# A change to a kernel

A Trainium2 kernel in raw Bass. Each change is traced through the code before it is run; then its result is given, and at the end why.

## The inputs

From the reference program:

~~~python
kernel_name = 'mk_adaln_d2_jaxref_r8_675e15'
~~~

The reference program's inputs, by name, type and shape:

~~~text
L0_attn_x: float32 [32, 256, 128]
L0_attn_Wq: float32 [128, 128]
L0_attn_Wk: float32 [128, 128]
L0_attn_Wv: float32 [128, 128]
L0_attn_Wbeta: float32 [64, 128]
L0_attn_bbeta: float32 [64]
L0_attn_Wmix: float32 [64, 128]
L0_attn_bmix: float32 [64]
L0_attn_Wout: float32 [128, 128]
L0_attn_bout: float32 [128]
L0_attn_ln_g: float32 [128]
L0_attn_ln_b: float32 [128]
L0_ffn_w_gate: float32 [352, 128]
L0_ffn_w_up: float32 [352, 128]
L0_ffn_w_down: float32 [128, 352]
L0_c: float32 [32, 128]
L0_wmod: float32 [128, 768]
L1_attn_ln1_w: float32 [128]
L1_attn_ln1_b: float32 [128]
L1_attn_ln2_w: float32 [128]
L1_attn_ln2_b: float32 [128]
L1_attn_time_decay: float32 [128]
L1_attn_time_first: float32 [128]
L1_attn_time_mix_k: float32 [1, 1, 128]
L1_attn_time_mix_v: float32 [1, 1, 128]
L1_attn_time_mix_r: float32 [1, 1, 128]
L1_attn_w_key: float32 [128, 128]
L1_attn_w_value: float32 [128, 128]
L1_attn_w_recept: float32 [128, 128]
L1_attn_w_output: float32 [128, 128]
L1_attn_f_time_mix_k: float32 [1, 1, 128]
L1_attn_f_time_mix_r: float32 [1, 1, 128]
L1_attn_f_w_key: float32 [128, 512]
L1_attn_f_w_recept: float32 [128, 128]
L1_attn_f_w_value: float32 [512, 128]
L1_ffn_w_gate: float32 [352, 128]
L1_ffn_w_up: float32 [352, 128]
L1_ffn_w_down: float32 [128, 352]
L1_c: float32 [32, 128]
L1_wmod: float32 [128, 768]
~~~

## The kernel

This version passes the check below. Parts that the changes do not touch are left out, as marked.

~~~python
import numpy as np
import concourse.bass as bass
from concourse import mybir
from contextlib import ExitStack
F32 = mybir.dt.float32
U32 = mybir.dt.uint32
NO_SIGN = 0x7FFFFFFF
ALU = mybir.AluOpType
ACT = mybir.ActivationFunctionType
AX = mybir.AxisListType
P = 128
H = 128
NB, T = 32, 256
SEQ = 2
TOK = SEQ * T
NT = TOK // P
PAIRS = NB // SEQ
NH, D, M = 32, 4, 2
I_FF = 352
BLK = 16
F4 = 512
KC = [(0, 128), (128, 128), (256, 96)]
LN_EPS = 1e-5
DEN_EPS = 1e-6
BMIN, BMAX = 0.85, 0.9995
EPS_INIT = -1e30
GUARD = 0.25
SCALE_MIN = 1e-12
MAGIC = float(2 ** 22)
MAGIC_LOW = float(1 + 2.0 ** -21)
TIE_DOWN = float(1 - 2.0 ** -24)
R0 = ["g", "b", "c1", "s", "gb"]
R1 = ["ga", "c1", "s", "gb"]
def shape_constants():
    row = np.arange(P)
    h, d = row // D, row % D
    ident = np.eye(P, dtype=np.float32)
    sel_num = (h[:, None] == np.arange(NH)[None, :]).astype(np.float32)
    zero = np.zeros_like(sel_num)
# ... lines 40 to 45 left out
    cos = np.tile(np.cos(freqs), (1, SEQ)).astype(np.float32)
    sin = np.tile(sign * np.sin(freqs), (1, SEQ)).astype(np.float32)
    parts = dict(ident=ident, sel_num=sel_num, sel_den0=sel_den[0], sel_den1=sel_den[1],
                 spread0=spread[0], spread1=spread[1], cos=cos, sin=sin)
    at, out = {}, []
# ... lines 51 to 56 left out
CONST_AT, CONST = shape_constants()
VECS = ["L1_attn_ln1_w", "L1_attn_ln1_b", "L1_attn_ln2_w", "L1_attn_ln2_b", "L1_attn_time_decay",
        "L1_attn_time_first", "L1_attn_time_mix_k", "L1_attn_time_mix_v", "L1_attn_time_mix_r",
        "L1_attn_f_time_mix_k", "L1_attn_f_time_mix_r"]
LOADED = 16 * 68
POOL_SETUP = 7
ACT_SILU, ACT_DECAY, ACT_MOD, ACT_WT = 2, 3, 11, 21
PE_MOD, PE_WT = 1, 2
DVE_SILU, DVE_WQ, DVE_ROWS, DVE_ALL = 4, 40, 65, 73
class Chain:
    def __init__(self, eng, sem, per_turn, turn, start=0):
        self.eng, self.sem, self.per, self.turn, self.n = eng, sem, per_turn, turn, start
    def __call__(self, ins):
        self.n += 1
        ins.then_inc(self.sem, 1)
        self.eng.wait_ge(self.sem, self.turn * self.per + self.n)
    def done(self):
        assert self.n == self.per, (self.n, self.per)
def after(eng, sem, turn, per_turn=1, nth=None):
    eng.wait_ge(sem, turn * per_turn + (per_turn if nth is None else nth))
def before(eng, sem, turn, per_turn=1):
    if isinstance(turn, int) and turn == 0:
        return
    eng.wait_ge(sem, turn * per_turn)
def build(nc, a, scratch, out):
    ctx = ExitStack()
    with ctx:
        def sb(name, shape):
            return ctx.enter_context(nc.sbuf_tensor(name, shape, F32))
        def sem(name):
            return ctx.enter_context(nc.semaphore(name))
        const = sb("const", [P, CONST.shape[1]])
        def cst(k):
            return const[:, CONST_AT[k][0]:CONST_AT[k][1]]
        ident = cst("ident")
        ones_row = sb("ones_row", [1, P])
        minus_half = sb("minus_half", [P, NT])
# ... lines 94 to 144 left out
        def part(rows, n):
            at[0] += n
            return flat[0:rows, at[0] - n:at[0]]
# ... lines 148 to 160 left out
        th = [sb(f"th{l}", [P, 2, I_FF]) for l in range(2)]
        hid = [sb(f"hid{l}", [P, NT, I_FF]) for l in range(2)]
        hidcol = [sb(f"hidcol{l}", [P, 3, TOK]) for l in range(2)]
        xs = [sb(f"xs{n}", [P, SEQ, T + 1]) for n in range(2)]
# ... lines 165 to 179 left out
        ps = [ctx.enter_context(nc.psum_tensor(f"ps{l}", [P, 4, 512], F32)) for l in range(2)]
# ... lines 181 to 188 left out
        LNS = ["a0", "z0", "f0", "a1", "b1", "c1", "f1"]
# ... lines 190 to 223 left out
        s_hch = [sem(f"chain_hidden{l}") for l in range(2)]
        s_hq = [sem(f"hidden_q{l}") for l in range(2)]
        s_hqT = [sem(f"hidden_qT{l}") for l in range(2)]
        s_hqc = [sem(f"hidden_q_copied{l}") for l in range(2)]
        s_down = [sem(f"down_mm{l}") for l in range(2)]
        s_dch = [sem(f"chain_down{l}") for l in range(2)]
        s_x24 = [sem("x2"), sem("x4")]
        s_kvr, s_thr = sem("kvr_mm"), sem("r_tanh")
        s_wch, s_wexp_in, s_wexp, s_wy = sem("chain_wkv"), sem("wkv_exponents"), sem("wkv_exps"), sem("wkv_y")
# ... lines 233 to 238 left out
        def bc(ap, n):
            return ap.unsqueeze(2).to_broadcast([P, SEQ, n, H])
        def by_seq(t):
            return t.rearrange("p (s t) h -> p s t h", s=SEQ)
        block = ctx.enter_context(nc.Block())
        def do(step, pair, *more):
            if not isinstance(pair, int) or 0 <= pair < PAIRS:
                step(pair, *more)
        def turns(eng, body):
            for n in range(3):
                body(n)
            with eng.Fori(3, PAIRS) as n:
                body(n)
            for n in range(PAIRS, PAIRS + 2):
                body(n)
        @block.sync
        def _(sp):
            n = [0]
            def load(dst, src):
                sp.dma_start(dst, src, allow_slow_non_contiguous=True).then_inc(s_load, 16)
                n[0] += 16
# ... lines 260 to 266 left out
            for l in range(2):
                for g, w in enumerate(("w_gate", "w_up")):
                    for c, (r0, rn) in enumerate(KC):
                        load(wraw[0:rn, l, g, c, :], a[f"L{l}_ffn_{w}"][r0:r0 + rn, :])
                load(wraw_d[:, l, :], a[f"L{l}_ffn_w_down"])
            for k, w in enumerate(("WqT", "WqT", "WkT", "WkT")):
                if k % 2 == 0:
                    load(wqk[:, k, :], a[w])
# ... lines 275 to 293 left out
            load(bout[:, :], a["L0_attn_bout"].unsqueeze(0))
            for n_, v in enumerate(VECS):
                load(vec[:, n_:n_ + 1], a[v].unsqueeze(1))
            for n_, w in enumerate(("w_key", "w_value", "w_recept")):
                load(w_kvr[:, n_, :], a[f"L1_attn_{w}"])
            load(w_o[:, :], a["L1_attn_w_output"])
# ... lines 300 to 306 left out
            def load_x(i):
                    if not (isinstance(i, int) and i == 0):
                        before(sp, s_xres, i)
                        before(sp, s_norm["a0"], i)
                    sp.dma_start(xin[:, :, :], x_v[i, :, :, :] if isinstance(i, int) else x_v[bass.ds(i, 1), :, :, :].squeeze(0)).then_inc(s_x, 16)
                    before(sp, s_x24[0], i)
                    rows(sp, 0, i)
            def load_rows1(j):
                before(sp, s_x24[1], j)
                rows(sp, 1, j)
            def body(n):
                do(load_x, n)
                do(load_rows1, n - 1)
            def rows(sp, l, i):
                lo, n_ = (0, len(R0)) if l == 0 else (len(R0) * H, len(R1))
                r = scratch.rearrange("(i s) n -> i s n", s=SEQ)
                r = r[i, :, :] if isinstance(i, int) else r[bass.ds(i, 1), :, :].squeeze(0)
                src = r[:, lo:lo + n_ * H].partition_broadcast(P)
                sp.dma_start(brow[l].rearrange("p s r h -> p s (r h)"), src).then_inc(s_brow[l], 16)
# ... lines 326 to 328 left out
        def _(pool):
            g = nc.gpsimd
            n = [0]
            def setup(ins):
                n[0] += 1
                ins.then_inc(s_set_pool, 1)
            g.memset(wraw[:, :, :, :, :], 0.0).then_inc(s_zero, 1)
            g.memset(minus_half[:, :], -0.5).then_inc(s_set_pool, 1)
            g.memset(ones_row[:, :], 1.0).then_inc(s_set_pool, 1)
            g.memset(beta[:, :, :], 0.0).then_inc(s_set_pool, 1)
            for n_ in range(2):
                g.memset(xs[n_][:, :, :], 0.0).then_inc(s_set_pool, 1)
            g.memset(epst[:, :, :], EPS_INIT).then_inc(s_set_pool, 1)
            g.memset(ab[:, :, :, :], 0.0).then_inc(s_set_pool, 1)
            assert POOL_SETUP == 7
            pool.wait_ge(s_set_pool, POOL_SETUP)
            def power(ln, l, i):
                after(pool, s_var[ln], i)
                g.tensor_tensor(rstd[l][:, :], var[l][:, :], minus_half[:, :], ALU.pow).then_inc(s_rstd[ln], 1)
            def power_a0(i):
                power("a0", 0, i)
            def power_z0(i):
                power("z0", 0, i)
            def power_f0(i):
                power("f0", 0, i)
            def power_a1(j):
                power("a1", 1, j)
            def power_b1(j):
                power("b1", 1, j)
            def power_c1(j):
                power("c1", 1, j)
            def power_f1(j):
                power("f1", 1, j)
            def resid(i):
                pool.wait_ge(s_x, 16 * i + 16)
                pool.wait_ge(s_brow[0], 16 * i + 16)
                before(pool, s_x1, i)
                g.tensor_tensor(by_seq(xres[:, :, :]), by_seq(xin[:, :, :]),
                                bc(brow[0][:, :, 1, :], NT // SEQ), ALU.add).then_inc(s_xres, 1)
            def square(j):
                for c in range(F4 // P):
                    after(pool, s_fkr, j, 4, c + 1)
                    g.tensor_tensor(fkr[:, c, :], fkr[:, c, :], fkr[:, c, :], ALU.mult).then_inc(s_fk2, 1)
            def body(n):
                do(power_a0, n)
                do(power_f1, n - 2)
                do(resid, n)
                do(power_a1, n - 1)
                do(power_z0, n)
                do(power_b1, n - 1)
                do(power_f0, n)
                do(power_c1, n - 1)
                do(square, n - 1)
            turns(pool, body)
        @block.scalar
        def _(act):
            s = nc.scalar
            n = [0]
            def setup(ins):
                n[0] += 1
                ins.then_inc(s_set_act, 1)
                act.wait_ge(s_set_act, n[0])
            act.wait_ge(s_load, LOADED)
            for l in range(2):
                setup(s.activation(rope[:, 0, l * NB:(l + 1) * NB], cT[:, l, :], ACT.Tanh, scale=0.5))
            assert n[0] == ACT_SILU
            setup(s.activation(neg_w[:, :], vec[:, 4:5], ACT.Exp))
            assert n[0] == ACT_DECAY
            act.wait_ge(s_set_pe, PE_MOD)
            for l in range(2):
                setup(s.activation(mod_rows[:, l, 0:384], ps[l][0:NB, 0, 0:384], ACT.Copy))
                setup(s.activation(mod_rows[:, l, 384:768], ps[l][0:NB, 1, 0:384], ACT.Copy))
                setup(s.activation(mod_cols[:, l, 0, :], ps[l][:, 2, 0:NB], ACT.Copy))
                setup(s.activation(mod_cols[:, l, 1, :], ps[l][:, 2, NB:2 * NB], ACT.Identity, bias=1.0))
            assert n[0] == ACT_MOD
            act.wait_ge(s_set_pe, PE_WT)
            for l in range(2):
                for g in range(2):
                    setup(s.activation(wguT[:, l, g, :], ps[l][:, g, 0:I_FF], ACT.Copy))
                for c, (r0, rn) in enumerate(KC):
                    setup(s.activation(wdT[0:rn, l, c, :], ps[l][0:rn, 2, c * P:(c + 1) * P], ACT.Copy))
            assert n[0] == ACT_WT
            def a1(i):
                after(act, s_normT["a0"], i)
                modulate(0, i)
            def c1(j):
                after(act, s_normT["a1"], j)
                modulate(1, j)
            def modulate(l, i):
                before(act, s_z if l == 0 else s_xm_mm, i)
                for q in range(SEQ):
                    k = i * SEQ + q
                    cols = slice(k, k + 1) if isinstance(i, int) else bass.ds(k, 1)
                    s.activation(hcol[l][:, q * T:(q + 1) * T], ps[l][:, 0, q * T:(q + 1) * T], ACT.Identity,
                                 bias=mod_cols[:, l, 0, cols], scale=mod_cols[:, l, 1, cols]).then_inc(s_hcol[l], 1)
            def a2(i):
                after(act, s_roped, i)
                s.activation(eqk[:, :, :], qk[:, :, :], ACT.Relu, scale=-1.0).then_inc(s_nexp, 1)
                after(act, s_nexp, i)
                s.activation(eqk[:, :, :], eqk[:, :, :], ACT.Exp, scale=-1.0).then_inc(s_expqk, 1)
            def a3(i):
                after(act, s_bm_mm, i)
                before(act, s_qs, i, M)
                before(act, s_share, i)
                for m in range(M):
                    s.activation(beta[:, m, :].rearrange("p (s t) -> p s t", s=SEQ)[:, :, 1:T],
                                 ps[0][:, m, :].rearrange("p (s t) -> p s t", s=SEQ)[:, :, 1:T],
                                 ACT.Tanh, bias=bbeta[:, m:m + 1], scale=0.5).then_inc(s_bm_th, 1)
                s.activation(mixp[:, :], ps[0][:, 2, 0:T], ACT.Tanh, bias=bmix[:, 2:3], scale=0.5).then_inc(s_bm_th, 1)
            def a3s(i):
                after(act, s_bm_th, i, 3)
                bt = beta.rearrange("p m (s t) -> p (m s) t", s=SEQ)[:, :, 1:T]
                s.activation(bt, bt, ACT.Copy, bias=0.5, scale=0.5).then_inc(s_bsg, 1)
                s.activation(mixp[:, :], mixp[:, :], ACT.Copy, bias=0.5, scale=0.5).then_inc(s_bsg, 1)
            def keep_x2(j):
                after(act, s_x24[0], j)
                before(act, s_x24[1], j)
                s.activation(x3[:, :, :], x2[:, :, :], ACT.Copy).then_inc(s_keep, 1)
            def a5(i):
                after(act, s_share_mm, i)
                before(act, s_y, i)
                s.activation(share_c.rearrange("p m (s t) -> p s m t", s=SEQ),
                             ps[0][:, 2:4, :].rearrange("p s (m t) -> p s m t", m=M), ACT.Copy).then_inc(s_share_c, 1)
            def b2(l, i):
                after(act, s_fqT[l], i)
                before(act, s_gu[l], i, NT)
                s.activation(hqcol[l][:, :], ps[l][:, 0, :], ACT.Copy).then_inc(s_fqc[l], 1)
            def b3(l, i, t):
                after(act, s_gu[l], i, NT, t + 1)
                if t >= 2:
                    after(act, s_hid[l], i, NT, t - 1)
                else:
                    before(act, s_hid[l], i, NT)
                s.activation(th[l][:, t % 2, :], ps[l][:, 2 * (t % 2), 0:I_FF], ACT.Tanh, scale=0.5).then_inc(s_th[l], 1)
            def b1(l, i):
                after(act, s_xn[l], i)
                s.activation(xmag[l][:, :], hq[l].rearrange("p t h -> p (t h)"), ACT.Abs, scale=MAGIC).then_inc(s_xmag[l], 1)
            def b4(l, i, k):
                after(act, s_hn[l], i, 2, k + 1)
                n = NT * I_FF // 2
                s.activation(hmag[:, k * n:(k + 1) * n], hid[l].rearrange("p t h -> p (t h)")[:, k * n:(k + 1) * n],
                             ACT.Abs, scale=MAGIC).then_inc(s_hmag[l], 1)
            def b5(l, i):
                for c, (r0, rn) in enumerate(KC):
                    after(act, s_hqT[l], i, 3, c + 1)
                    if c == 0:
                        before(act, s_down[l], i)
                    s.activation(hidcol[l][0:rn, c, :], ps[l][0:rn, c, :], ACT.Copy).then_inc(s_hqc[l], 1)
            def c2(j):
                after(act, s_normT["b1"], j)
                before(act, s_kvr, j)
                s.activation(xs[0][:, :, 1:T + 1], ps[1][:, 2, :].rearrange("p (s t) -> p s t", s=SEQ), ACT.Identity,
                             bias=vec[:, 1:2], scale=vec[:, 0:1]).then_inc(s_xs[0], 1)
            def c3(j):
                after(act, s_kvr, j)
                before(act, s_wy, j)
                s.activation(thr[:, :], ps[1][:, 2, :], ACT.Tanh, scale=0.5).then_inc(s_thr, 1)
            def c4(j):
                after(act, s_wexp_in, j)
                for k, (sign, bias) in enumerate(((-1.0, 0.0), (-1.0, less[:, 1:2]), (1.0, 0.0), (1.0, less[:, 0:1]))):
                    ins = s.activation(ex[:, k, :], wa[:, :], ACT.Relu, bias=bias, scale=sign)
                ins.then_inc(s_wrel, 1)
                after(act, s_wrel, j)
                s.activation(ex[:, 2:4, :], ex[:, 2:4, :], ACT.Exp, scale=-1.0).then_inc(s_wexp, 1)
                s.activation(ex[:, 0:2, :], ex[:, 0:2, :], ACT.Exp, scale=-1.0).then_inc(s_wexp, 1)
            def c5(j):
                after(act, s_xm_mm, j)
                before(act, s_x3, j)
                s.activation(xm[:, :, :], ps[1][:, 0, :].rearrange("p (t h) -> p t h", h=H), ACT.Copy).then_inc(s_xm, 1)
            def c5n(j):
                after(act, s_normT["c1"], j)
                before(act, s_fr_mm, j)
                s.activation(xs[1][:, :, 1:T + 1], ps[1][:, 1, :].rearrange("p (s t) -> p s t", s=SEQ), ACT.Identity,
                             bias=vec[:, 3:4], scale=vec[:, 2:3]).then_inc(s_xs[1], 1)
                after(act, s_xs[1], j)
                before(act, s_fk_mm, j, 4)
                s.activation(xk[:, :].rearrange("p (s t) -> p s t", s=SEQ), xs[1][:, :, 0:T], ACT.Identity,
                             scale=omix[:, 3:4]).then_inc(s_lxf, 1)
            def c6(j):
                for c in range(F4 // P):
                    after(act, s_fk_mm, j, 4, c + 1)
                    if c == 0:
                        before(act, s_vk_mm, j)
                    s.activation(fkr[:, c, :], ps[1][:, 2 + c % 2, :], ACT.Relu).then_inc(s_fkr, 1)
                after(act, s_fr_mm, j)
                before(act, s_x3, j)
                s.activation(fth[:, :, :], ps[1][:, 0, :].rearrange("p (t h) -> p t h", h=H), ACT.Tanh, scale=0.5).then_inc(s_fth, 1)
            def layer(step, l):
                return lambda pair, *more: step(l, pair, *more)
            def body(n):
                do(a1, n)
                do(layer(b1, 1), n - 2)
                do(a2, n)
                do(layer(b2, 1), n - 2)
                do(layer(b3, 1), n - 2, 0)
                do(layer(b3, 1), n - 2, 1)
                do(layer(b3, 1), n - 2, 2)
                do(layer(b3, 1), n - 2, 3)
                do(a3, n)
                do(a3s, n)
                do(layer(b4, 1), n - 2, 0)
                do(layer(b4, 1), n - 2, 1)
                do(a5, n)
                do(layer(b5, 1), n - 2)
                do(c1, n - 1)
                do(store, n - 2)
                do(keep_x2, n - 1)
                do(layer(b1, 0), n)
                do(c2, n - 1)
                do(layer(b2, 0), n)
                do(layer(b3, 0), n, 0)
                do(layer(b3, 0), n, 1)
                do(c3, n - 1)
                do(c4, n - 1)
                do(layer(b3, 0), n, 2)
                do(layer(b3, 0), n, 3)
                do(layer(b4, 0), n, 0)
                do(c5, n - 1)
                do(layer(b4, 0), n, 1)
                do(c5n, n - 1)
                do(layer(b5, 0), n)
                do(c6, n - 1)
            def store(j):
                after(act, s_x24[1], j)
                dst = out_v[j, :, :, :] if isinstance(j, int) else out_v[bass.ds(j, 1), :, :, :].squeeze(0)
                act.dma_start(dst, x4[:, :, :]).then_inc(s_out, 16)
            turns(act, body)
        @block.tensor
        def _(pe):
            t_ = nc.tensor
            n = [0]
            def setup(ins):
                n[0] += 1
                ins.then_inc(s_set_pe, 1)
            pe.wait_ge(s_const, 16)
            pe.wait_ge(s_set_dve, DVE_SILU)
            for l in range(2):
                for k in range(2):
                    t_.matmul(ps[l][0:NB, k, 0:384], cT[:, l, :], wmod[:, l, k * 384:(k + 1) * 384], start=True, stop=True)
                for k in range(2):
                    last = t_.matmul(ps[l][:, 2, k * NB:(k + 1) * NB], wmod[:, l, k * H:(k + 1) * H], cT[:, l, :],
                                     start=True, stop=True)
            setup(last)
            assert n[0] == PE_MOD
            pe.wait_ge(s_set_act, ACT_MOD)
            pe.wait_ge(s_set_dve, DVE_WQ)
            for l in range(2):
                for g in range(2):
                    for c, (r0, rn) in enumerate(KC):
                        t_.transpose(ps[l][:, g, r0:r0 + rn], wraw[0:rn, l, g, c, :], ident[0:rn, 0:rn])
                for c, (r0, rn) in enumerate(KC):
                    last = t_.transpose(ps[l][0:rn, 2, c * P:(c + 1) * P], wraw_d[:, l, r0:r0 + rn], ident)
            setup(last)
            assert n[0] == PE_WT
            pe.wait_ge(s_set_act, ACT_WT)
            pe.wait_ge(s_set_dve, DVE_ALL)
            pe.wait_ge(s_set_pool, POOL_SETUP)
            def turn(src, dst, out_sem):
                for t in range(NT):
                    last = t_.transpose(dst[:, t * P:(t + 1) * P], src[:, t, :], ident)
                last.then_inc(out_sem, 1)
            def a1(i):
                after(pe, s_norm["a0"], i)
                before(pe, s_x24[0], i)
                turn(norm[0], ps[0][:, 0, :], s_normT["a0"])
            def a2(i):
                after(pe, s_hcol[0], i, SEQ)
                for k in range(4):
                    last = t_.matmul(ps[0][:, k, :], wqk[:, k, :], hcol[0][:, :], start=True, stop=True)
                last.then_inc(s_qk_mm, 1)
            def a3(i):
                after(pe, s_rope_mul, i)
                for c in range(D):
                    last = t_.matmul(ps[0][:, c, :], wv_rep[:, c, :], hcol[0][:, :], start=True, stop=True)
                last.then_inc(s_v_mm, 1)
            def a3b(i):
                after(pe, s_outer, i)
                for m in range(M):
                    t_.matmul(ps[0][:, m, :], wb_rep[:, m, :], hcol[0][:, :], start=True, stop=True)
                for q in range(SEQ):
                    last = t_.matmul(ps[0][q * 64:(q + 1) * 64, 2, 0:T], wmix_d[:, :], hcol[0][:, q * T:(q + 1) * T],
                                     start=True, stop=True)
                last.then_inc(s_bm_mm, 1)
            def a4(i, m):
                after(pe, s_bm_th, i, 3)
                after(pe, s_qs, i, M, m + 1)
                for c in range(D):
                    t_.matmul(ps[0][c * NH:(c + 1) * NH, m, :], cst("sel_num"), state[:, m, c, :], start=True, stop=True,
                              tile_position=(0, c * NH))
                for q in range(SEQ):
                    last = t_.matmul(ps[0][q * 64:(q + 1) * 64, 2, 0:T], cst(f"sel_den{m}"),
                                     state[:, m, D, q * T:(q + 1) * T], start=(m == 0), stop=(m == M - 1))
                last.then_inc(s_num, 1)
            def a5(i):
                after(pe, s_share, i)
                for m in range(M):
                    for q in range(SEQ):
                        last = t_.matmul(ps[0][:, 2 + q, m * T:(m + 1) * T], cst(f"spread{m}")[q * 64:(q + 1) * 64, :],
                                         share[q * 64:(q + 1) * 64, :], start=True, stop=True)
                last.then_inc(s_share_mm, 1)
            def a6(i):
                after(pe, s_y, i)
                for t in range(NT):
                    dst = ps[0][:, 0, t * P:(t + 1) * P]
                    t_.matmul(dst, ycol[:, 0, t * P:(t + 1) * P], woutT[:, :], start=True, stop=False)
                    t_.matmul(dst, hcol[0][:, t * P:(t + 1) * P], ident, start=False, stop=False)
                    last = t_.matmul(dst, ones_row[:, :], bout[:, :], start=False, stop=True)
                last.then_inc(s_z, 1)
            def b2(l, i):
                after(pe, s_fq[l], i)
                turn(hq[l], ps[l][:, 0, :], s_fqT[l])
            def b3(l, i, t):
                after(pe, s_fqc[l], i)
                if t >= 2:
                    after(pe, s_hid[l], i, NT, t - 1)
                for g in range(2):
                    last = t_.matmul(ps[l][:, 2 * (t % 2) + g, 0:I_FF], hqcol[l][:, t * P:(t + 1) * P],
                                     wguT[:, l, g, :], start=True, stop=True)
                last.then_inc(s_gu[l], 1)
            def b5(l, i):
                after(pe, s_hq[l], i, 2)
                for c, (r0, rn) in enumerate(KC):
                    for t in range(NT):
                        last = t_.transpose(ps[l][0:rn, c, t * P:(t + 1) * P], hid[l][:, t, r0:r0 + rn], ident)
                    last.then_inc(s_hqT[l], 1)
                after(pe, s_hqc[l], i, 3)
                for t in range(NT):
                    for c, (r0, rn) in enumerate(KC):
                        last = t_.matmul(ps[l][:, 3, t * P:(t + 1) * P], hidcol[l][0:rn, c, t * P:(t + 1) * P],
                                         wdT[0:rn, l, c, :], start=(c == 0), stop=(c == 2))
                last.then_inc(s_down[l], 1)
            def c1(j):
                after(pe, s_norm["a1"], j)
                before(pe, s_x24[1], j)
                turn(norm[1], ps[1][:, 0, :], s_normT["a1"])
            def c1r(j):
                after(pe, s_hcol[1], j, SEQ)
                for t in range(NT):
                    last = t_.transpose(ps[1][:, 1, t * P:(t + 1) * P], hcol[1][:, t * P:(t + 1) * P], ident)
                last.then_inc(s_hrow, 1)
            def c2(j):
                after(pe, s_norm["b1"], j)
                turn(norm[1], ps[1][:, 2, :], s_normT["b1"])
            def shifted(dst, k, src):
                dst = dst.rearrange("p (s t) -> p s t", s=SEQ)
                t_.matmul(dst, w_mixed[:, k, 0, :], src[:, :, 1:T + 1], start=True, stop=False)
                return t_.matmul(dst, w_mixed[:, k, 1, :], src[:, :, 0:T], start=False, stop=True)
            def c3(j):
                after(pe, s_xs[0], j)
                for k in range(3):
                    last = shifted(ps[1][:, k, :], k, xs[0])
                last.then_inc(s_kvr, 1)
            def c5(j):
                after(pe, s_wy, j)
                for t in range(NT):
                    dst = ps[1][:, 0, t * P:(t + 1) * P]
                    t_.matmul(dst, wy[:, t * P:(t + 1) * P], w_o[:, :], start=True, stop=False)
                    last = t_.matmul(dst, hcol[1][:, t * P:(t + 1) * P], ident, start=False, stop=True)
                last.then_inc(s_xm_mm, 1)
            def c5n(j):
                after(pe, s_norm["c1"], j)
                turn(norm[1], ps[1][:, 1, :], s_normT["c1"])
            def c6(j):
                after(pe, s_xs[1], j)
                after(pe, s_xm, j)
                for t in range(NT):
                    dst = ps[1][:, 0, t * P:(t + 1) * P]
                    q, o = t // (NT // SEQ), (t % (NT // SEQ)) * P
                    t_.matmul(dst, xs[1][:, q, o + 1:o + 1 + P], w_mixed[:, 3, 0, :], start=True, stop=False)
                    last = t_.matmul(dst, xs[1][:, q, o:o + P], w_mixed[:, 3, 1, :], start=False, stop=True)
                last.then_inc(s_fr_mm, 1)
                after(pe, s_xk, j)
                for c in range(F4 // P):
                    if c >= 2:
                        after(pe, s_fkr, j, 4, c - 1)
                    t_.matmul(ps[1][:, 2 + c % 2, :], fw_key[:, c * P:(c + 1) * P], xk[:, :], start=True, stop=True)\
                        .then_inc(s_fk_mm, 1)
            def c6b(j):
                after(pe, s_fk2, j, 4)
                for t in range(NT):
                    for c in range(F4 // P):
                        last = t_.matmul(ps[1][:, 1, t * P:(t + 1) * P], fkr[:, c, t * P:(t + 1) * P], fw_val[:, c, :],
                                         start=(c == 0), stop=(c == F4 // P - 1))
                last.then_inc(s_vk_mm, 1)
            def layer(step, l):
                return lambda pair, *more: step(l, pair, *more)
            def body(n):
                do(a1, n)
                do(a2, n)
                do(layer(b2, 1), n - 2)
                do(layer(b3, 1), n - 2, 0)
                do(layer(b3, 1), n - 2, 1)
                do(a3, n)
                do(layer(b3, 1), n - 2, 2)
                do(layer(b3, 1), n - 2, 3)
                do(a3b, n)
                do(a4, n, 0)
                do(a4, n, 1)
                do(a5, n)
                do(layer(b5, 1), n - 2)
                do(c1, n - 1)
                do(a6, n)
                do(c1r, n - 1)
                do(layer(b2, 0), n)
                do(c2, n - 1)
                do(layer(b3, 0), n, 0)
                do(layer(b3, 0), n, 1)
                do(c3, n - 1)
                do(layer(b3, 0), n, 2)
                do(layer(b3, 0), n, 3)
                do(c5, n - 1)
                do(c5n, n - 1)
                do(layer(b5, 0), n)
                do(c6, n - 1)
                do(c6b, n - 1)
            turns(pe, body)
        @block.vector
        def _(dve):
            v = nc.vector
            n = [0]
            def setup(ins):
                n[0] += 1
                ins.then_inc(s_set_dve, 1)
                dve.wait_ge(s_set_dve, n[0])
            def spread(t, nb):
                return t.unsqueeze(2).to_broadcast([P, nb, BLK])
            def scale_blocks(link, src, dst, at, nb, put_back, floor):
                top, scale, inv, back = (blk[:, k, at:at + nb] for k in range(4))
                link(v.tensor_reduce(top, src, AX.X, ALU.max, apply_absolute_value=True))
                v.tensor_scalar(back, top, -put_back, -SCALE_MIN, ALU.mult, ALU.min)
                link(v.tensor_scalar(scale, top, 1 / 6.0, floor, ALU.mult, ALU.max))
                link(v.reciprocal(inv, scale))
                return v.scalar_tensor_tensor(dst, src, TIE_DOWN, spread(inv, nb), ALU.mult, ALU.mult)
            def round_blocks(link, dst, mag, at, nb):
                low = MAGIC_LOW * MAGIC
                link(v.scalar_tensor_tensor(dst, mag, low, dst, ALU.max, ALU.add))
                link(v.scalar_tensor_tensor(dst, mag, low, dst, ALU.max, ALU.subtract))
                return v.tensor_tensor(dst, dst, spread(blk[:, 3, at:at + nb], nb), ALU.mult)
            def quantize(link, src, dst, mag, nb):
                link(scale_blocks(link, src, dst, 0, nb, 1 / 6.0, SCALE_MIN))
                m3 = mag.rearrange("p (b e) -> p b e", e=BLK)
                link(v.tensor_scalar(m3.bitcast(U32), dst.bitcast(U32), NO_SIGN, None, ALU.bitwise_and))
                link(v.tensor_scalar(m3, m3, MAGIC, None, ALU.mult))
                link(round_blocks(link, dst, m3, 0, nb))
            dve.wait_ge(s_load, LOADED)
# ... lines 774 to 842 left out
            def normalize(ln, l, i, tile):
                after(dve, s_rstd[ln], i)
                for t in range(NT):
                    ins = v.tensor_scalar(norm[l][:, t, :], tile(t), mv[l][:, t, 0:1], rstd[l][:, t:t + 1],
                                          ALU.subtract, ALU.mult)
                ins.then_inc(s_norm[ln], 1)
            def a1s(i):
                dve.wait_ge(s_x, 16 * i + 16)
                statistics("a0", 0, i, lambda t: xin[:, t, :])
            def a1n(i):
                before(dve, s_normT["a0"], i)
                normalize("a0", 0, i, lambda t: xin[:, t, :])
            def a2(i):
                after(dve, s_qk_mm, i)
                lo, hi = CONST_AT["cos"][0], CONST_AT["sin"][1]
                tab = const[:, lo:hi].unsqueeze(1).to_broadcast([P, 2, 2 * TOK])
                v.tensor_tensor(rope.rearrange("p (q r) t -> p q (r t)", q=2), ps[0].rearrange("p (q r) t -> p q (r t)", q=2),
                                tab, ALU.mult).then_inc(s_rope_mul, 1)
                after(dve, s_rope_mul, i)
                r4 = rope.rearrange("p (q r) t -> p q r t", q=2)
                v.tensor_tensor(qk[:, :, :], r4[:, :, 0, :], r4[:, :, 1, :], ALU.add).then_inc(s_roped, 1)
            def a2p(i):
                after(dve, s_expqk, i)
                v.scalar_tensor_tensor(phi[:, :, :], qk[:, :, :], 0.0, eqk[:, :, :], ALU.max, ALU.add).then_inc(s_phi, 1)
            def a3(i):
                after(dve, s_v_mm, i)
                after(dve, s_phi, i)
                v.tensor_tensor(outer[:, :, :], ps[0][:, :, :], phi[:, 1:2, :].to_broadcast([P, D, TOK]), ALU.mult)\
                    .then_inc(s_outer, 1)
            def a3b(i):
                after(dve, s_bsg, i, 2)
                bt = beta.rearrange("p m (s t) -> p (m s) t", s=SEQ)[:, :, 1:T]
                v.tensor_scalar(bt, bt, BMIN, BMAX, ALU.max, ALU.min).then_inc(s_bch, 1)
            def a4(i, m):
                after(dve, s_bch, i)
                before(dve, s_num, i, M)
                for c in range(D + 1):
                    src = outer[:, c, :] if c < D else phi[:, 1, :]
                    ins = v.tensor_tensor_scan(state[:, m, c, :], beta[:, m, :], src, 0.0, ALU.mult, ALU.add)
                ins.then_inc(s_scan, 1)
                after(dve, s_scan, i, M, m + 1)
                v.tensor_tensor(state[:, m, :, :], state[:, m, :, :], phi[:, 0:1, :].to_broadcast([P, D + 1, TOK]), ALU.mult)\
                    .then_inc(s_qs, 1)
            def a5(i):
                link = Chain(dve, s_shch, 2, i)
                after(dve, s_num, i, M)
                before(dve, s_share_mm, i)
                link(v.tensor_scalar(share[:, :], ps[0][:, 2, 0:T], DEN_EPS, None, ALU.add))
                link(v.reciprocal(share[:, :], share[:, :]))
                v.tensor_tensor(share[:, :], share[:, :], mixp[:, :], ALU.mult).then_inc(s_share, 1)
                link.done()
            def a5y(i):
                link = Chain(dve, s_ych, 1, i)
                after(dve, s_share_c, i)
                before(dve, s_z, i)
                link(v.tensor_tensor(ycol[:, :, :], ps[0][:, 0:2, :], share_c[:, :, :], ALU.mult))
                v.tensor_tensor(ycol[:, 0, :], ycol[:, 0, :], ycol[:, 1, :], ALU.add).then_inc(s_y, 1)
                link.done()
            def a6s(i):
                after(dve, s_z, i)
                statistics("z0", 0, i, lambda t: ps[0][:, 0, t * P:(t + 1) * P])
            def scaled(l, i, ln, chain, per, tile, mul, add, dst, done):
                link = Chain(dve, chain, per, i)
                after(dve, s_rstd[ln], i)
                for t in range(NT):
                    ins = v.scalar_tensor_tensor(dst[:, t, :], tile(t), mv[l][:, t, 0:1], mul(t), ALU.subtract, ALU.mult)
                link(ins)
                for t in range(NT):
                    ins = v.scalar_tensor_tensor(dst[:, t, :], dst[:, t, :], rstd[l][:, t:t + 1], add(t), ALU.mult, ALU.add)
                ins.then_inc(done, 1)
                return link
            def a6x(i):
                after(dve, s_xres, i)
                dve.wait_ge(s_brow[0], 16 * i + 16)
                scaled(0, i, "z0", s_x1ch, 1, lambda t: ps[0][:, 0, t * P:(t + 1) * P],
                       lambda t: brow[0][:, t // 2, 0, :], lambda t: xres[:, t, :], x1, s_x1).done()
            def b1s(l, i):
                after(dve, (s_x1, s_x3)[l], i)
                src = (x1, x3)[l]
                statistics(f"f{l}", l, i, lambda t: src[:, t, :])
# ... lines 923 to 934 left out
            def b1q(l, i):
                link = Chain(dve, s_fch2[l], 2, i)
                after(dve, s_xmag[l], i)
                w = hq[l].rearrange("p t (b e) -> p (t b) e", e=BLK)
                m3 = xmag[l].rearrange("p (b e) -> p b e", e=BLK)
                round_blocks(link, w, m3, 0, NT * H // BLK).then_inc(s_fq[l], 1)
                link.done()
            def b3(l, i, t):
                after(dve, s_th[l], i, NT, t + 1)
                if t == 0:
                    before(dve, s_hqT[l], i, 3)
                b = 2 * (t % 2)
                v.scalar_tensor_tensor(hid[l][:, t, :], th[l][:, t % 2, :], 1.0, ps[l][:, b, 0:I_FF], ALU.add, ALU.mult)\
                    .then_inc(s_gch[l], 1)
                after(dve, s_gch[l], i, NT, t + 1)
                v.tensor_tensor(hid[l][:, t, :], hid[l][:, t, :], ps[l][:, b + 1, 0:I_FF], ALU.mult).then_inc(s_hid[l], 1)
            HALF = NT * I_FF // BLK // 2
            def b4(l, i, k):
                link = Chain(dve, s_hch[l], 6, i, 3 * k)
                after(dve, s_hid[l], i, NT, 2 * k + 2)
                w = hid[l].rearrange("p t (b e) -> p (t b) e", e=BLK)[:, k * HALF:(k + 1) * HALF, :]
                scale_blocks(link, w, w, k * HALF, HALF, 0.5 / 6.0, 2 * SCALE_MIN).then_inc(s_hn[l], 1)
            def b4q(l, i, k):
                link = Chain(dve, s_hch2[l], 4, i, 2 * k)
                after(dve, s_hmag[l], i, 2, k + 1)
                w = hid[l].rearrange("p t (b e) -> p (t b) e", e=BLK)[:, k * HALF:(k + 1) * HALF, :]
                m3 = hmag.rearrange("p (b e) -> p b e", e=BLK)[:, k * HALF:(k + 1) * HALF, :]
                round_blocks(link, w, m3, k * HALF, HALF).then_inc(s_hq[l], 1)
            def b6(l, i):
                link = Chain(dve, s_dch[l], 1, i)
                after(dve, s_down[l], i)
                names, src, dst = (R0, R1)[l], (x1, x3)[l], (x2, x4)[l]
                if l == 1:
                    if not (isinstance(i, int) and i == 0):
                        dve.wait_ge(s_out, 16 * i)
                link(v.tensor_tensor(by_seq(dtmp[:, :, :]), ps[l][:, 3, :].rearrange("p (s t h) -> p s t h", s=SEQ, h=H),
                                     bc(brow[l][:, :, names.index("gb"), :], NT // SEQ), ALU.mult))
                v.tensor_tensor(dst[:, :, :], dtmp[:, :, :], src[:, :, :], ALU.add).then_inc(s_x24[l], 1)
                link.done()
            def c1s(j):
                after(dve, s_x24[0], j)
                statistics("a1", 1, j, lambda t: x2[:, t, :])
            def c1n(j):
                normalize("a1", 1, j, lambda t: x2[:, t, :])
            def c2s(j):
                after(dve, s_hrow, j)
                statistics("b1", 1, j, lambda t: ps[1][:, 1, t * P:(t + 1) * P])
            def c2n(j):
                normalize("b1", 1, j, lambda t: ps[1][:, 1, t * P:(t + 1) * P])
            seqs = lambda ap: ap.rearrange("p (s t) -> p s t", s=SEQ)
            def c4a(j):
                link = Chain(dve, s_wch, 7, j)
                after(dve, s_kvr, j)
                for q in range(SEQ):
                    ins = v.tensor_tensor_scan(epst[:, q, 1:T + 1], neg_w[:, 0:1].to_broadcast([P, T]),
                                               ps[1][:, 0, q * T:(q + 1) * T], EPS_INIT, ALU.add, ALU.max)
                link(ins)
                before(dve, s_wexp, j, 2)
                v.scalar_tensor_tensor(seqs(wa[:, :]), epst[:, :, 0:T], neg_w[:, 0:1], seqs(ps[1][:, 0, :]),
                                       ALU.add, ALU.subtract).then_inc(s_wexp_in, 1)
            def c4b(j):
                link = Chain(dve, s_wch, 7, j, 1)
                after(dve, s_wexp, j, 2)
# ... lines 998 to 1010 left out
                link(v.reciprocal(nd[:, 1, :], nd[:, 1, :]))
                link(v.tensor_tensor(nd[:, 0, :], nd[:, 0, :], nd[:, 1, :], ALU.mult))
                after(dve, s_thr, j)
                before(dve, s_xm_mm, j)
                v.scalar_tensor_tensor(wy[:, :], thr[:, :], 1.0, nd[:, 0, :], ALU.add, ALU.mult).then_inc(s_wy, 1)
                link.done()
            def c5s(j):
                after(dve, s_xm, j)
                statistics("c1", 1, j, lambda t: xm[:, t, :])
            def c5n(j):
                normalize("c1", 1, j, lambda t: xm[:, t, :])
            def c5k(j):
                after(dve, s_lxf, j)
                v.scalar_tensor_tensor(seqs(xk[:, :]), xs[1][:, :, 1:T + 1], vec[:, 9:10], seqs(xk[:, :]), ALU.mult, ALU.add)\
                    .then_inc(s_xk, 1)
            def c7(j):
                link = Chain(dve, s_cch, 3, j)
                after(dve, s_keep, j)
                after(dve, s_vk_mm, j)
                after(dve, s_fth, j)
                dve.wait_ge(s_brow[1], 16 * j + 16)
                link(v.scalar_tensor_tensor(fth[:, :, :], fth[:, :, :], 1.0, ps[1][:, 1, :].rearrange("p (t h) -> p t h", h=H), ALU.add, ALU.mult))
                link(v.scalar_tensor_tensor(fth[:, :, :], fth[:, :, :], 0.5, xm[:, :, :], ALU.mult, ALU.add))
                link(v.tensor_tensor(by_seq(fth[:, :, :]), by_seq(fth[:, :, :]), bc(brow[1][:, :, 0, :], NT // SEQ), ALU.mult))
                v.tensor_tensor(x3[:, :, :], fth[:, :, :], x3[:, :, :], ALU.add).then_inc(s_x3, 1)
                link.done()
            def layer(step, l):
                return lambda pair, *more: step(l, pair, *more)
            def body(n):
                do(a1s, n)
                do(c7, n - 2)
                do(a1n, n)
                do(layer(b1s, 1), n - 2)
                do(layer(b1, 1), n - 2)
                do(a2, n)
                do(layer(b1q, 1), n - 2)
                do(a2p, n)
                do(layer(b3, 1), n - 2, 0)
                do(layer(b3, 1), n - 2, 1)
                do(a3, n)
                do(layer(b3, 1), n - 2, 2)
                do(layer(b3, 1), n - 2, 3)
                do(layer(b4, 1), n - 2, 0)
                do(layer(b4, 1), n - 2, 1)
                do(a3b, n)
                do(a4, n, 0)
                do(a4, n, 1)
                do(a5, n)
                do(layer(b4q, 1), n - 2, 0)
                do(layer(b4q, 1), n - 2, 1)
                do(a5y, n)
                do(c1s, n - 1)
                do(c1n, n - 1)
                do(layer(b6, 1), n - 2)
                do(a6s, n)
                do(c2s, n - 1)
                do(a6x, n)
                do(layer(b1s, 0), n)
                do(c2n, n - 1)
                do(layer(b1, 0), n)
                do(layer(b1q, 0), n)
                do(c4a, n - 1)
                do(layer(b3, 0), n, 0)
                do(layer(b3, 0), n, 1)
                do(c4b, n - 1)
                do(layer(b3, 0), n, 2)
                do(layer(b3, 0), n, 3)
                do(layer(b4, 0), n, 0)
                do(layer(b4, 0), n, 1)
                do(c5s, n - 1)
                do(layer(b4q, 0), n, 0)
                do(c5n, n - 1)
                do(layer(b4q, 0), n, 1)
                do(c5k, n - 1)
                do(layer(b6, 0), n)
            turns(dve, body)
_TURNED = {"WqT": "L0_attn_Wq", "WkT": "L0_attn_Wk", "WvT": "L0_attn_Wv", "WbetaT": "L0_attn_Wbeta",
           "WmixT": "L0_attn_Wmix", "WoutT": "L0_attn_Wout", "L0_cT": "L0_c", "L1_cT": "L1_c"}
_AS_THEY_ARE = ["L0_attn_bbeta", "L0_attn_bmix", "L0_attn_bout", "L0_attn_ln_g", "L0_attn_ln_b",
                "L0_ffn_w_gate", "L0_ffn_w_up", "L0_ffn_w_down", "L0_wmod", "L1_wmod",
                "L1_attn_ln1_w", "L1_attn_ln1_b", "L1_attn_ln2_w", "L1_attn_ln2_b", "L1_attn_time_decay",
                "L1_attn_time_first", "L1_attn_time_mix_k", "L1_attn_time_mix_v", "L1_attn_time_mix_r",
                "L1_attn_w_key", "L1_attn_w_value", "L1_attn_w_recept", "L1_attn_w_output",
                "L1_attn_f_time_mix_k", "L1_attn_f_time_mix_r", "L1_attn_f_w_key", "L1_attn_f_w_recept",
                "L1_attn_f_w_value", "L1_ffn_w_gate", "L1_ffn_w_up", "L1_ffn_w_down"]
def kernel(**inputs):
    import numpy as _np
    import concourse.bacc as _bacc
    from concourse import mybir as _mybir
    from concourse.bass_utils import run_bass_kernel_spmd as _run
    nc = _bacc.Bacc("TRN2", target_bir_lowering=False, num_devices=1)
    given = {"x": _np.ascontiguousarray(inputs["L0_attn_x"]), "const": CONST}
    for name, source in _TURNED.items():
        given[name] = _np.ascontiguousarray(inputs[source].T)
    for name in _AS_THEY_ARE:
        v = _np.ascontiguousarray(inputs[name])
        given[name] = v.reshape(-1) if v.ndim == 3 else v
    arrays, a = {}, {}
    for name, v in given.items():
        arrays[f"in_{name}"] = v
        a[name] = nc.dram_tensor(f"in_{name}", v.shape, _mybir.dt.from_np(v.dtype), kind="ExternalInput").ap()
    scratch = nc.dram_tensor("seq_rows", (NB, (len(R0) + len(R1)) * H), _mybir.dt.float32, kind="Internal").ap()
    out = nc.dram_tensor("out", (NB, T, H), _mybir.dt.float32, kind="ExternalOutput").ap()
    build(nc, a, scratch, out)
    r = _run(nc, [arrays], core_ids=[0])
    return r.results[0]["out"]
~~~

## The check

Each version is built for the chip and then run in the instruction-level simulator with its race detector on. The run must end, and the outputs must be finite and agree with the reference within bounds. A version can fail by a data race, a semaphore race, a deadlock, NaN or inf, wrong values, a read of memory that it has not written, or a refusal by the build. The simulator fills memory that was never written with NaN and refuses most reads of bytes that still belong to an earlier tile.

## Change 1, to the kernel above

~~~diff
--- before.py
+++ after.py
@@ -371,6 +371,7 @@
                     g.tensor_tensor(fkr[:, c, :], fkr[:, c, :], fkr[:, c, :], ALU.mult).then_inc(s_fk2, 1)
             def body(n):
                 do(power_a0, n)
+                do(square, n - 2)
                 do(power_f1, n - 2)
                 do(resid, n)
                 do(power_a1, n - 1)
@@ -378,7 +379,6 @@
                 do(power_b1, n - 1)
                 do(power_f0, n)
                 do(power_c1, n - 1)
-                do(square, n - 1)
             turns(pool, body)
         @block.scalar
         def _(act):
@@ -488,6 +488,7 @@
                 for k, (sign, bias) in enumerate(((-1.0, 0.0), (-1.0, less[:, 1:2]), (1.0, 0.0), (1.0, less[:, 0:1]))):
                     ins = s.activation(ex[:, k, :], wa[:, :], ACT.Relu, bias=bias, scale=sign)
                 ins.then_inc(s_wrel, 1)
+            def c4e(j):
                 after(act, s_wrel, j)
                 s.activation(ex[:, 2:4, :], ex[:, 2:4, :], ACT.Exp, scale=-1.0).then_inc(s_wexp, 1)
                 s.activation(ex[:, 0:2, :], ex[:, 0:2, :], ACT.Exp, scale=-1.0).then_inc(s_wexp, 1)
@@ -510,15 +511,19 @@
                     if c == 0:
                         before(act, s_vk_mm, j)
                     s.activation(fkr[:, c, :], ps[1][:, 2 + c % 2, :], ACT.Relu).then_inc(s_fkr, 1)
+            def c6h(j):
                 after(act, s_fr_mm, j)
                 before(act, s_x3, j)
                 s.activation(fth[:, :, :], ps[1][:, 0, :].rearrange("p (t h) -> p t h", h=H), ACT.Tanh, scale=0.5).then_inc(s_fth, 1)
             def layer(step, l):
                 return lambda pair, *more: step(l, pair, *more)
             def body(n):
+                do(c6, n - 2)
+                do(layer(b5, 0), n - 1)
                 do(a1, n)
+                do(c6h, n - 2)
+                do(a2, n)
                 do(layer(b1, 1), n - 2)
-                do(a2, n)
                 do(layer(b2, 1), n - 2)
                 do(layer(b3, 1), n - 2, 0)
                 do(layer(b3, 1), n - 2, 1)
@@ -531,10 +536,9 @@
                 do(a5, n)
                 do(layer(b5, 1), n - 2)
                 do(c1, n - 1)
-                do(store, n - 2)
                 do(keep_x2, n - 1)
+                do(c2, n - 1)
                 do(layer(b1, 0), n)
-                do(c2, n - 1)
                 do(layer(b2, 0), n)
                 do(layer(b3, 0), n, 0)
                 do(layer(b3, 0), n, 1)
@@ -542,12 +546,12 @@
                 do(c4, n - 1)
                 do(layer(b3, 0), n, 2)
                 do(layer(b3, 0), n, 3)
+                do(c4e, n - 1)
                 do(layer(b4, 0), n, 0)
                 do(c5, n - 1)
                 do(layer(b4, 0), n, 1)
                 do(c5n, n - 1)
-                do(layer(b5, 0), n)
-                do(c6, n - 1)
+                do(store, n - 2)
             def store(j):
                 after(act, s_x24[1], j)
                 dst = out_v[j, :, :, :] if isinstance(j, int) else out_v[bass.ds(j, 1), :, :, :].squeeze(0)
@@ -589,10 +593,11 @@
                 last.then_inc(out_sem, 1)
             def a1(i):
                 after(pe, s_norm["a0"], i)
-                before(pe, s_x24[0], i)
+                before(pe, s_hqc[0], i, 3)
                 turn(norm[0], ps[0][:, 0, :], s_normT["a0"])
             def a2(i):
                 after(pe, s_hcol[0], i, SEQ)
+                before(pe, s_x24[0], i)
                 for k in range(4):
                     last = t_.matmul(ps[0][:, k, :], wqk[:, k, :], hcol[0][:, :], start=True, stop=True)
                 last.then_inc(s_qk_mm, 1)
@@ -646,11 +651,14 @@
                                      wguT[:, l, g, :], start=True, stop=True)
                 last.then_inc(s_gu[l], 1)
             def b5(l, i):
-                after(pe, s_hq[l], i, 2)
-                for c, (r0, rn) in enumerate(KC):
-                    for t in range(NT):
-                        last = t_.transpose(ps[l][0:rn, c, t * P:(t + 1) * P], hid[l][:, t, r0:r0 + rn], ident)
-                    last.then_inc(s_hqT[l], 1)
+                for k in range(2):
+                    after(pe, s_hq[l], i, 2, k + 1)
+                    for c, (r0, rn) in enumerate(KC):
+                        for t in range(2 * k, 2 * k + 2):
+                            last = t_.transpose(ps[l][0:rn, c, t * P:(t + 1) * P], hid[l][:, t, r0:r0 + rn], ident)
+                        if k == 1:
+                            last.then_inc(s_hqT[l], 1)
+            def b5d(l, i):
                 after(pe, s_hqc[l], i, 3)
                 for t in range(NT):
                     for c, (r0, rn) in enumerate(KC):
@@ -713,19 +721,24 @@
             def layer(step, l):
                 return lambda pair, *more: step(l, pair, *more)
             def body(n):
+                do(c6, n - 2)
+                do(layer(b5, 0), n - 1)
                 do(a1, n)
+                do(layer(b5d, 0), n - 1)
+                do(c6b, n - 2)
                 do(a2, n)
+                do(a3, n)
                 do(layer(b2, 1), n - 2)
                 do(layer(b3, 1), n - 2, 0)
                 do(layer(b3, 1), n - 2, 1)
-                do(a3, n)
+                do(a3b, n)
                 do(layer(b3, 1), n - 2, 2)
                 do(layer(b3, 1), n - 2, 3)
-                do(a3b, n)
                 do(a4, n, 0)
                 do(a4, n, 1)
+                do(layer(b5, 1), n - 2)
                 do(a5, n)
-                do(layer(b5, 1), n - 2)
+                do(layer(b5d, 1), n - 2)
                 do(c1, n - 1)
                 do(a6, n)
                 do(c1r, n - 1)
@@ -738,9 +751,6 @@
                 do(layer(b3, 0), n, 3)
                 do(c5, n - 1)
                 do(c5n, n - 1)
-                do(layer(b5, 0), n)
-                do(c6, n - 1)
-                do(c6b, n - 1)
             turns(pe, body)
         @block.vector
         def _(dve):
@@ -1038,16 +1048,17 @@
                 return lambda pair, *more: step(l, pair, *more)
             def body(n):
                 do(a1s, n)
+                do(a1n, n)
+                do(layer(b6, 0), n - 1)
                 do(c7, n - 2)
-                do(a1n, n)
+                do(a2, n)
                 do(layer(b1s, 1), n - 2)
                 do(layer(b1, 1), n - 2)
-                do(a2, n)
                 do(layer(b1q, 1), n - 2)
                 do(a2p, n)
+                do(a3, n)
                 do(layer(b3, 1), n - 2, 0)
                 do(layer(b3, 1), n - 2, 1)
-                do(a3, n)
                 do(layer(b3, 1), n - 2, 2)
                 do(layer(b3, 1), n - 2, 3)
                 do(layer(b4, 1), n - 2, 0)
@@ -1055,11 +1066,11 @@
                 do(a3b, n)
                 do(a4, n, 0)
                 do(a4, n, 1)
-                do(a5, n)
                 do(layer(b4q, 1), n - 2, 0)
                 do(layer(b4q, 1), n - 2, 1)
+                do(a5, n)
+                do(c1s, n - 1)
                 do(a5y, n)
-                do(c1s, n - 1)
                 do(c1n, n - 1)
                 do(layer(b6, 1), n - 2)
                 do(a6s, n)
@@ -1072,17 +1083,16 @@
                 do(c4a, n - 1)
                 do(layer(b3, 0), n, 0)
                 do(layer(b3, 0), n, 1)
-                do(c4b, n - 1)
                 do(layer(b3, 0), n, 2)
                 do(layer(b3, 0), n, 3)
+                do(c4b, n - 1)
                 do(layer(b4, 0), n, 0)
+                do(c5s, n - 1)
                 do(layer(b4, 0), n, 1)
-                do(c5s, n - 1)
+                do(c5n, n - 1)
                 do(layer(b4q, 0), n, 0)
-                do(c5n, n - 1)
+                do(c5k, n - 1)
                 do(layer(b4q, 0), n, 1)
-                do(c5k, n - 1)
-                do(layer(b6, 0), n)
             turns(dve, body)
 _TURNED = {"WqT": "L0_attn_Wq", "WkT": "L0_attn_Wk", "WvT": "L0_attn_Wv", "WbetaT": "L0_attn_Wbeta",
            "WmixT": "L0_attn_Wmix", "WoutT": "L0_attn_Wout", "L0_cT": "L0_c", "L1_cT": "L1_c"}
~~~

### Trace

**Step 1. The hunks, in order.**
- Pool: `square` moves from the end of `body` (n-1) to second place (n-2). It touches `fkr`, `s_fkr` and `s_fk2`.
- ACT: `c4` is split into `c4` and `c4e` (`ex`, `s_wrel`, `s_wexp`). `c6` is split into `c6` and `c6h` (`fth`, ps[1] bank 0).
- ACT `body`: `c6`(n-2), `b5`(0,n-1) and `c6h` go to the front, `a2` moves ahead of `b1`(1), `c2`(n-1) moves ahead of `b1`(0,n), and `c4e` and `store` move later.
- PE: `a1` waits on `s_hqc[0]` instead of `s_x24[0]`, and `a2` takes the `s_x24[0]` wait. `b5` transposes by halves, and `b5d` holds the down matmuls in bank 3.
- PE `body`: `c6`, `b5`(0), `b5d`(0) and `c6b` go to the next trip's front. `a3`, `a3b`, `b5`(1) and `b5d`(1) shift. The stretch from `b2`(0,n) to `b3`(0,n,2) is untouched.
- DVE `body`: `b6`(0,n-1) goes near the front, and `a1n`, `a2`, `a3`, `a5`, `c1s`, `c4b`, `c5s`, `c5n` and `c5k` shift.

**Step 2. Trip ranges.** Does every shifted step still run for pairs 0 to 15? `turns` runs n = 0, 1, 2, then 3 to 15 in the loop, then 16 and 17. `c6`(n-2) covers 0 at n=2 and 15 at n=17; `b5`(0,n-1) covers 0 at n=1 and 15 at n=16. In the loop n-2 is at least 1. Every pair is covered.

**Step 3. Pool `square`.** It waits `after(pool, s_fkr, j, 4, c + 1)`. Those increments come from ACT `c6`(n-2), first in ACT's trip, fed by PE `c6`(n-2), first in PE's trip. Only `power_a0`(n) precedes it on Pool, and that needs DVE `a1s`(n), first on DVE. No cycle forms there.

**Step 4. Bank 0 of ps[0] at the new `a1`.** Can `turn(norm[0], ps[0][:, 0, :], ...)` overwrite hidden transposes not yet copied? At n=1 the wait is `s_hqc[0]` >= 3, the three copies of ACT `b5`(0,0). At n=5 it is 15. Bank 3 still belongs to `b5d` and `b6`, but `a1` does not touch it; `a2` writes all four banks only after `before(pe, s_x24[0], i)`, which `b6`(0,i-1) raises after reading bank 3. This is ordered.

**Step 5. `b5` by halves.** Is half 0 of `hid` complete at `s_hq` = 2i+1? One half is 44 blocks of 16, or 704 elements, which is rows t=0,1 of 352 each. The banks it overwrites (0 to 2) were read by DVE `b3` for t=2,3, and `b4`(…,1) waits `after(dve, s_hid[l], i, NT, 2 * k + 2)` = 4i+4 before `b4q`(…,0) on DVE in both layers. `s_hqT` is raised only when k == 1, so three increments per pair remain. The counts agree.

**Step 6. ps[1] at the trip boundary.** `c6` writes bank 0 after `s_xm`, and banks 2 and 3 after `c5`, which followed `s_wy` (itself behind `s_thr`). `c6b` writes bank 1 after `s_fk2`, hence after `c6`'s wait on `s_xs[1]`, whose producer read bank 1. `b2`(1,n-2) then takes bank 0 only after `s_fq[1]`, which follows `c7` and `s_fth`. The chain holds.

**Step 7. `x2` under the moved `b6`(0,n-1).** `keep_x2`(n-2) reads the old value. ACT issues it before `b5`(0,n-1), whose `s_hqc[0]` leads through `b5d` to `s_down[0]`, on which `b6` waits. The Trainium skill's page "PSUM — Partial Sum Buffer" calls the ScalarE queue strict FIFO, and a later ACT completion stands behind this one. No fault is shown.

**Step 8. First half of the trip, for cycles.** PE runs `c6`, `b5`(0), `a1`, `b5d`(0), `c6b`, `a2`, `a3`. ACT runs `c6`, `b5`(0), `a1`, `c6h`, `a2`. DVE runs `a1s`, `a1n`, `b6`(0), `c7`, `a2`. Each wait meets an earlier entry on the other queue: `a1n` needs `power_a0`; `b6` needs `b5d`, which needs ACT `b5`; `c7` needs `c6b` and `c6h`; DVE `a2` needs PE `a2`. Later, PE `b5`(1) needs `b4q`(1), which DVE places before `a5`; PE `a5` then needs DVE `a5`, and `b5d`(1) needs ACT `b5`(1), which follows ACT `a5`. These advance.

**Step 9. `c2` ahead of `b1`(0,n) on ACT.** Does PE reach its `c2`(n-1) without ACT's `b1`(0,n)? ACT now runs
`do(keep_x2, n - 1)`, `do(c2, n - 1)`, `do(layer(b1, 0), n)`.
ACT `c2` starts with `after(act, s_normT["b1"], j)`. The only printed producer is PE `c2`: `turn(norm[1], ps[1][:, 2, :], s_normT["b1"])`. PE's unchanged order is `do(c1r, n - 1)`, `do(layer(b2, 0), n)`, `do(c2, n - 1)`.

PE `b2`(0,n) starts with `after(pe, s_fq[l], i)`. `s_fq[0]` is raised by DVE `b1q`(0,n), which waits `after(dve, s_xmag[l], i)`. `s_xmag[0]` is raised by ACT `b1`(0,n), now behind ACT `c2`(n-1).

By hand:
- n=0: `c2`(-1) is skipped, and `b1`(0,0) brings `s_xmag[0]` to 1 and `s_fq[0]` to 1.
- n=1: ACT `c2`(0) waits `s_normT["b1"]` >= 1, and it is 0. PE stands at `b2`(0,1) waiting `s_fq[0]` >= 2, and it is 1. DVE stands at `b1q`(0,1) waiting `s_xmag[0]` >= 2, and it is 1. The raise to 2 belongs to ACT `b1`(0,1), behind the blocked `c2`(0).

The cycle is ACT `c2`(0) → PE `c2`(0) → PE `b2`(0,1) → DVE `b1q`(0,1) → ACT `b1`(0,1) → ACT `c2`(0).

**Step 10. Could something break the cycle?** A wait on an engine holds what that engine issues next, and the Trainium skill's page "TensorE: Matmul & The Clock Gate" allows PE only an LDWEIGHTS pull-ahead, with matmuls in program order. PE `c2` therefore cannot overtake `b2`. In the old ACT order, `b1`(0,n) preceded `c2`(n-1), so `s_xmag[0]` came first. DVE `c2n` is before `b1`(0) and does not help. This stop is certain on every schedule.

**Step 11. Remaining places.** `c4e` still sits before the ACT step that depends on DVE `c4b`'s result: `c5`(n-1) needs `s_xm_mm`, hence `s_wy`. DVE `c4b` follows `b3`(0,n,3), whose ACT `b3` precedes `c4e`. `store` only moves later on ACT; the next `b6`(1) waits `s_out` in a later trip. `statistics` and part of `c4b` are left out, and the verdict does not depend on them.

**Step 12. Weighing.** No race was found in the work that precedes the block. The ACT/PE/DVE cycle is met in trip n=1 at pair 0 of layer 1, before any output is stored. The forecast is a run that stops with ACT, PE and DVE waiting on one another.

Verdict before the run: it deadlocks (chance of passing: 2 in 100).

### Result

The version deadlocked.

~~~text
DeadlockException: Deadlock detected!
simulate(): machine quiescent with 55 timeline(s) still parked — deadlock:
  core 0 I-1139: parked on SemWait { wait: SyncWait { sync_type: semaphore, id: 193, ant_name: Some("ffn_xq0"), wait_mode: sem_ge_imm, wait_value: Some(2), wait_reg: None }, receive_overhead_ns: 29 }
  core 0 I-137: parked on SemWait { wait: SyncWait { sync_type: semaphore, id: 223, ant_name: Some("x2"), wait_mode: sem_ge_imm, wait_value: Some(2), wait_reg: None }, receive_overhead_ns: 0 }
  core 0 I-208: parked on SemWait { wait: SyncWait { sync_type: semaphore, id: 117, ant_name: Some("var_c1"), wait_mode: sem_ge_imm, wait_value: Some(1), wait_reg: None }, receive_overhead_ns: 35 }
~~~

## Trying a fix

Step 9 names this cycle: `ffn_xq0` >= 2, likely `s_fq[0]`, is PE `b2`(0,1). `x2` >= 2 is likely SP `load_x`(2), and `var_c1` >= 1 Pool `power_c1`(0), both downstream. Moving PE `c2` before `b2` keeps ACT's new order. The message shows three of 55.

~~~diff
--- before.py
+++ after.py
@@ -743,6 +743,6 @@
                 do(a6, n)
                 do(c1r, n - 1)
+                do(c2, n - 1)
                 do(layer(b2, 0), n)
-                do(c2, n - 1)
                 do(layer(b3, 0), n, 0)
                 do(layer(b3, 0), n, 1)
~~~

PE `c2` now needs only `s_norm["b1"]`, which DVE `c2n` raises before `b1`(0,n), so ACT `c2` and then `b1`(0,n) can advance. Bank 2 of ps[1] is free there: `b5d`(1) already waited for the copies in `s_hqc[1]`. No count changes. The other moved steps trace without a cycle, but left-out lines such as buffer views could hide a race, so some doubt remains. Chance of passing: 86 in 100.

The patched version passed the check.

The run confirms that PE `c2` ahead of `b2` ends the stop and that no other moved step fails this check; the patched version was not run on a chip. The patch cures the fault, keeps ACT's new order and adds no wait. PE gives up its old order of `b2`(0,n) before `c2`(n-1), which ACT's new order had already made impossible. The semaphores named `ffn_xq0` and `var_c1` are made in left-out lines, and the doubt over buffer views rests on left-out lines too. The name `x2` is printed, in `s_x24 = [sem("x2"), sem("x4")]`; the message does not name the engine that waits on it.

## Why change 1 failed

Two engines that both take a pair of dependent steps must take them in compatible orders. The rule comes from the code: each engine's stream issues in order and stops at `wait_ge`, so a raise that stands behind a blocked wait cannot come. Before the change, ACT ran `b1`(0,n) ahead of `c2`(n-1), which suited PE's order of `b2` before `c2`. The Trainium skill's page "Debugging Trainium Hangs" names unsatisfiable semaphore waits as a cause, so a chip would hang too (not run).

The trace in hindsight. The forecast was right, with the right cause. Step 9 decided it, and its values recount correctly. Step 5's 44 blocks and 704 elements and step 4's 15 also recount.

Step 7 leans on queue FIFO to infer that the earlier ACT read has completed; that is an inference about the chip that the result does not settle. The patched version's pass agrees with steps 3, 8 and 11, which found no further stop. `statistics` and part of `c4b` stay unseen.

To carry over. When a step moves ahead of another on one engine, compare the order of their partner steps on each other engine and follow the first trip where both run: two queues close a cycle when the earlier step on each waits, directly or through a third engine, for the later step on the other.
